# A change to a kernel

A Trainium2 kernel in raw Bass. Each change is traced through the code before it is run; then its result is given, and at the end why.

## The inputs

From the reference program:

~~~python
kernel_name = 'mk_cond_resid_d1_seqx_r4_b29770'
_drawn_inputs = setup_inputs
def setup_inputs(seed: int=0):
    np.random.seed(seed)
    _w = jnp.asarray
    def _rec_inputs():
        import jax
        import jax.numpy as jnp
        _rk = jax.random.key(seed)
        x = -0.000125 + 0.9999 * jax.random.normal(jax.random.fold_in(_rk, 1), (8, 256, 256), jnp.float32)
        _lenS = 256 - jax.random.randint(jax.random.fold_in(_rk, 7), (8,), 0, max(1, 256 // 4) + 1, jnp.int32)
        _lenS2 = 256 - jax.random.randint(jax.random.fold_in(_rk, 8), (8,), 0, max(1, 256 // 4) + 1, jnp.int32)
        cond_1024 = -0.00493535 + 1.00056 * jax.random.normal(jax.random.fold_in(_rk, 11), (8, 256), jnp.float32)
        return (x, cond_1024)
    x, cond_1024 = _rec_inputs()
    def _L0_cond_setup():
        import jax, jax.numpy as jnp
        import numpy as np
        def _lstm(x, h0, Wx, Wh, b):
            H = h0.shape[1]
            xW = jnp.einsum('ntd,dk->ntk', x, Wx) + b
            c0 = jnp.zeros_like(h0)
            def step(carry, xw_t):
                prev_h, prev_c = carry
                a = xw_t + prev_h @ Wh
                i = jax.nn.sigmoid(a[:, :H])
                f = jax.nn.sigmoid(a[:, H:2 * H])
                o = jax.nn.sigmoid(a[:, 2 * H:3 * H])
                g = jnp.tanh(a[:, 3 * H:])
                next_c = f * prev_c + i * g
                next_h = o * jnp.tanh(next_c)
                return ((next_h, next_c), next_h)
            _, hs = jax.lax.scan(step, (h0, c0), jnp.swapaxes(xW, 0, 1))
            return jnp.swapaxes(hs, 0, 1)
        key = jax.random.key(seed)
        k_x, k_h0, k_wx, k_wh = jax.random.split(key, 4)
        N, T, D, H = (64, 128, 256, 256)
        x = jax.random.normal(k_x, (N, T, D), dtype=jnp.float32)
        h0 = jax.random.normal(k_h0, (N, H), dtype=jnp.float32)
        Wx = jax.random.normal(k_wx, (D, 4 * H), dtype=jnp.float32) / jnp.sqrt(jnp.float32(D))
        Wh = jax.random.normal(k_wh, (H, 4 * H), dtype=jnp.float32) / jnp.sqrt(jnp.float32(H))
        b = jnp.zeros((4 * H,), dtype=jnp.float32)
        return {'x': x, 'h0': h0, 'Wx': Wx, 'Wh': Wh, 'b': b}
    _L0_cond_all = _L0_cond_setup()
    _L0_cond_in = {k: v for k, v in _L0_cond_all.items() if k in ('Wx', 'Wh', 'b')}
    del _L0_cond_all
    return {'x': x, 'cond_1024': cond_1024, 'L0_cond_Wx': _L0_cond_in['Wx'], 'L0_cond_Wh': _L0_cond_in['Wh'], 'L0_cond_b': _L0_cond_in['b']}
def setup_inputs(seed=0):
    import zlib
    import numpy as np
    out = dict(_drawn_inputs(seed))
    spreads = {'L0_cond_b': (0.0, 0.1)}
    factors = {'cond_1024': 4.727}
    for name, (base, spread) in spreads.items():
        noise = np.random.default_rng([zlib.crc32(name.encode()), seed]).standard_normal(out[name].shape)
        drawn = base * np.exp(spread * noise) if base else spread * noise
        out[name] = jnp.asarray(drawn.astype(out[name].dtype))
    for name, factor in factors.items():
        out[name] = (out[name] * factor).astype(out[name].dtype)
    return out
~~~

## The kernel

This version passes the check below.

~~~python
from contextlib import ExitStack
import concourse.bass as bass
from concourse import mybir
F32 = mybir.dt.float32
ALU = mybir.AluOpType
ACT = mybir.ActivationFunctionType
def lstm_residual_kernel(nc, x, cond, Wx, Wh, b, out):
    N, T, D = x.shape
    HID = cond.shape[1]
    P = 128
    U = 32
    NJ = P // U
    NC = HID // P
    NM = 4 * NC
    I, F, O, G = range(4)
    BLOCK = P // N
    NBLK = T // BLOCK
    BODY = 4
    NBODY = T // BODY
    QUAD = BODY * N
    PER = BLOCK // BODY
    W = QUAD
    LEAD = 2
    FIRST = BLOCK + LEAD
    BANKS = 6
    STEP = 2 * BANKS * N
    assert D == HID and NC == 2 and T % BLOCK == 0
    PLACE = {(F, 0): 0, (I, 0): 2, (G, 0): 3, (F, 1): 4, (I, 1): 6, (G, 1): 7, (O, 0): 8, (O, 1): 10}
    GAIN = {I: 1.0, F: 1.0, O: 1.0, G: 2.0}
    H_AT = NC * P
    H0_AT = NC * FIRST * N
    B_AT = H0_AT + NC * N
    x_steps = x.rearrange("n t d -> t n d")
    out_steps = out.rearrange("n t d -> t n d")
    with ExitStack() as ctx:
        def sb(name, shape, dt=F32):
            return ctx.enter_context(nc.sbuf_tensor(name, shape, dt))
        def pb(name):
            return ctx.enter_context(nc.psum_tensor(name, [P, 512], F32))
        def sem(name):
            return ctx.enter_context(nc.semaphore(name))
        wx = sb("wx", [P, NC, 4 * HID])
        wh = sb("wh", [P, NC, 4 * HID])
        wx_piece = [sb(f"wx_piece{s}", [P, P]) for s in range(BODY)]
        b_in = sb("b_in", [NM, P])
        bias = sb("bias", [P, NM])
        ident = sb("ident", [P, P])
        cond_in = sb("cond_in", [N, HID])
        x_first = sb("x_first", [P, D])
        x_lead = sb("x_lead", [LEAD * N, D])
        x_rows = sb("x_rows", [P, D])
        xT_first = sb("xT_first", [P, NC, FIRST * N])
        x_quad = sb("x_quad", [QUAD, D])
        xT = sb("xT", [P, NC, P])
        xT_next = sb("xT_next", [P, NC, P])
        signal = sb("signal", [1, T])
        xproj_first = sb("xproj_first", [P, FIRST, STEP])
        xproj = [sb(f"xproj{i}", [P, BLOCK, STEP]) for i in range(2)]
        y = sb("y", [QUAD, NBODY, D])
        h = sb("h", [P, NC, BODY, N])
        f_gate = sb("f_gate", [P, NC, N])
        o_gate = sb("o_gate", [P, NC, N])
        scan = sb("scan", [P, NC, 2, 3 * N])
        states = sb("states", [P, NC, 3 * N])
        tanh_c = sb("tanh_c", [P, NC, N])
        gates_ps = ctx.enter_context(nc.psum_tensor("gates_ps", [P, BANKS, 512], F32))
        proj_ps = pb("proj_ps")
        turn_ps = pb("turn_ps")
        def preact(t, bank, count):
            at = N * ((t - 1) % BODY)
            return gates_ps[:, bank, 0:2 * W].rearrange("p (g w) -> p g w", w=W)[:, 0:count, at:at + N]
        def scan_by(c):
            return scan[:, c, 0, :].rearrange("p (n e) -> p e n", e=3)
        def scan_add(c):
            return scan[:, c, 1, :].rearrange("p (n e) -> p e n", e=3)
        def i_and_g(c):
            flat = scan[:, c, :, :].rearrange("p k e -> p (k e)")
            return flat[:, 2:2 + 2 * (3 * N - 2)].rearrange("p (g e) -> p g e", g=2)[:, :, 0:3 * N - 2:3]
        def c_of(c):
            return states[:, c, :].rearrange("p (n e) -> p e n", e=3)[:, 2, :]
        def projected(t):
            if t < FIRST:
                return xproj_first[:, t, :]
            return xproj[(t - LEAD) // BLOCK % 2][:, (t - LEAD) % BLOCK, :]
        first_ps = [proj_ps, *(gates_ps[:, i, :] for i in range(BANKS)), turn_ps]
        FIRST_ORDER = (NM - 1, *range(NM - 1))
        BY_DVE, BY_ACT = FIRST_ORDER[0:NC * 2], FIRST_ORDER[NC * 2:NM]
        wx_loaded = [sem(f"wx_loaded{c}") for c in range(NC)]
        wh_loaded = sem("wh_loaded")
        b_loaded = sem("b_loaded")
        cond_loaded = sem("cond_loaded")
        x_first_loaded = sem("x_first_loaded")
        x_rows_loaded = sem("x_rows_loaded")
        x_quad_loaded = sem("x_quad_loaded")
        y_loaded = [sem(f"y_loaded{i}") for i in range(4)]
        piece_loaded = [sem(f"piece_loaded{s}") for s in range(BODY)]
        y_stored = sem("y_stored")
        ident_set = sem("ident_set")
        zeros_set = sem("zeros_set")
        bias_set = sem("bias_set")
        pads_set = sem("pads_set")
        wh_scaled = sem("wh_scaled")
        x_turned = sem("x_turned")
        xT_first_set = sem("xT_first_set")
        x_copied = sem("x_copied")
        piece_go = sem("piece_go")
        piece_done = sem("piece_done")
        xproj_ready = sem("xproj_ready")
        seeded = sem("seeded")
        f_done = [sem(f"f_done{c}") for c in range(NC)]
        ig_done = [sem(f"ig_done{c}") for c in range(NC)]
        o_done = [sem(f"o_done{c}") for c in range(NC)]
        f_ready = [sem(f"f_ready{c}") for c in range(NC)]
        scan_ready = [sem(f"scan_ready{c}") for c in range(NC)]
        c_ready = [sem(f"c_ready{c}") for c in range(NC)]
        factors_ready = [sem(f"factors_ready{c}") for c in range(NC)]
        h_ready = [sem(f"h_ready{c}") for c in range(NC)]
        h_turned = sem("h_turned")
        y_ready = sem("y_ready")
        block = ctx.enter_context(nc.Block())
        @block.sync
        def _(sp):
            def load_quad(g):
                t0 = FIRST + BLOCK + BODY * g
                t0, t1 = (t0, min(t0 + BODY, T)) if t0 < T else (T - BODY, T)
                sp.dma_start(x_quad[0:(t1 - t0) * N, :], x_steps[t0:t1]).then_inc(x_quad_loaded, 16)
            def load_y(w):
                sp.dma_start(y[:, w, :], x_steps[BODY * w:BODY * (w + 1)]).then_inc(y_loaded[w % 4], 16)
            def store_y(w):
                sp.wait_ge(y_ready, w + 1)
                sp.dma_start(out_steps[BODY * w:BODY * (w + 1)], y[:, w, :]).then_inc(y_stored, 16)
            def load_piece(i):
                m, c = divmod(i % (NM * NC), NC)
                sp.dma_start(wx_piece[i % BODY][:, :], Wx[P * c:P * (c + 1), P * m:P * (m + 1)]
                             ).then_inc(piece_loaded[i % BODY], 16)
            sp.dma_start(x_first[:, :], x_steps[0:BLOCK]).then_inc(x_first_loaded, 16)
            sp.dma_start(x_lead[:, :], x_steps[BLOCK:FIRST]).then_inc(x_first_loaded, 16)
            sp.dma_start(wx[:, 0, :], Wx[0:P, :]).then_inc(wx_loaded[0], 16)
            sp.dma_start(x_rows[:, :], x_steps[FIRST:FIRST + BLOCK]).then_inc(x_rows_loaded, 16)
            sp.dma_start(wh[:, 0, :], Wh[0:P, :]).then_inc(wh_loaded, 16)
            for i in range(BODY):
                load_piece(i)
            load_quad(0)
            load_y(0)
            load_y(1)
            for w in range(NBODY):
                for s in range(BODY):
                    t = BODY * w + s
                    if t + BODY < T:
                        sp.wait_ge(piece_done, NM + t + 1)
                        load_piece(t + BODY)
                    if s == 0 and w + 2 < NBODY:
                        load_y(w + 2)
                    if s == 2 and w > 0:
                        store_y(w - 1)
                    if s == 2 and w + 1 < NBODY:
                        sp.wait_ge(x_turned, w + 3)
                        load_quad(w + 1)
            store_y(NBODY - 1)
            sp.wait_ge(y_stored, 16 * NBODY)
        @block.gpsimd
        def _(pool):
            nc.gpsimd.memset(ident[:, :], 0.0).then_inc(ident_set, 1)
            pool.wait_ge(ident_set, 1)
            nc.gpsimd.affine_select(out=ident[:, :], in_=ident[:, :], compare_op=ALU.not_equal, fill=1.0,
                                    base=0, pattern=[[-1, P]], channel_multiplier=1).then_inc(ident_set, 1)
            for tile in (xproj_first, *xproj):
                nc.gpsimd.memset(tile[:, :, :], 0.0).then_inc(pads_set, 1)
            for w in range(NBODY):
                for s in range(BODY):
                    t = BODY * w + s
                    if s == 2:
                        pool.wait_ge(x_quad_loaded, 16 * (w + 1))
                        if w > 0:
                            pool.wait_ge(y_ready, w)
                    if t % NC == 0:
                        pool.wait_ge(xproj_ready, BLOCK + t)
                    pool.wait_ge(piece_loaded[s], 16 * (w + 1))
                    if t % BLOCK == 0:
                        pool.wait_ge(x_copied, t + 1)
                    if t % BLOCK == 0 and t > 0:
                        pool.wait_ge(piece_done, NM + t)
                        nc.gpsimd.tensor_copy(xT[:, :, :], xT_next[:, :, :]).then_inc(piece_go, 1)
                    else:
                        nc.gpsimd.memset(signal[:, t:t + 1], 0.0).then_inc(piece_go, 1)
        @block.scalar
        def _(act):
            act.dma_start(b_in[:, :], b.rearrange("(m p) -> m p", p=P)).then_inc(b_loaded, 16)
            act.dma_start(cond_in[:, :], cond[:, :]).then_inc(cond_loaded, 16)
            act.dma_start(wx[:, 1, :], Wx[P:2 * P, :]).then_inc(wx_loaded[1], 16)
            act.dma_start(wh[:, 1, :], Wh[P:2 * P, :]).then_inc(wh_loaded, 16)
            def seed(t, banks):
                if t == 0:
                    act.wait_ge(xproj_ready, BLOCK)
                elif t >= FIRST and (t - LEAD) % BLOCK == 0:
                    act.wait_ge(xproj_ready, BLOCK * ((t - LEAD) // BLOCK + 1))
                at = N * ((t - 1) % BODY)
                places = projected(t).rearrange("p (r g n) -> p r g n", g=2, n=N)
                return nc.scalar.copy(gates_ps[:, banks, 0:2 * W].rearrange("p r (g w) -> p r g w", w=W)[:, :, :, at:at + N],
                                      places[:, banks, :, :])
            def copy_quad(w):
                act.wait_ge(x_turned, w + 3)
                nc.scalar.copy(xT_next[:, :, QUAD * (w % PER):QUAD * (w % PER + 1)],
                               turn_ps[:, 0:NC * QUAD].rearrange("p (c r) -> p c r", c=NC)).then_inc(x_copied, BODY)
            early, late = slice(0, 3), slice(3, BANKS)
            def forget(t, c):
                act.wait_ge(f_done[c], t + 1)
                nc.scalar.activation(f_gate[:, c:c + 1, :], preact(t, 2 * c, 1), ACT.Sigmoid).then_inc(f_ready[c], 1)
            def enter(t, c):
                act.wait_ge(ig_done[c], t + 1)
                nc.scalar.activation(i_and_g(c), preact(t, 2 * c + 1, 2), ACT.Sigmoid).then_inc(scan_ready[c], 1)
            def output(t, c):
                act.wait_ge(o_done[c], t + 1)
                return nc.scalar.activation(o_gate[:, c:c + 1, :], preact(t, 4 + c, 1), ACT.Sigmoid)
            def cell(t, c):
                act.wait_ge(c_ready[c], t + 1)
                return nc.scalar.activation(tanh_c[:, c, :], c_of(c), ACT.Tanh)
            act.wait_ge(zeros_set, 1)
            nc.scalar.activation(o_gate[:, :, :], states[:, :, 0:N], ACT.Sigmoid)
            act.wait_ge(bias_set, 2)
            act.wait_ge(pads_set, 3)
            for m in BY_ACT:
                q, c = divmod(m, NC)
                at = N * PLACE[q, c]
                act.wait_ge(piece_done, FIRST_ORDER.index(m) + 1)
                nc.scalar.activation(xproj_first[:, :, at:at + N],
                                     first_ps[m][:, 0:FIRST * N].rearrange("p (t n) -> p t n", n=N), ACT.Identity,
                                     bias=bias[:, m:m + 1], scale=GAIN[q]).then_inc(xproj_ready, NC)
            seed(0, early)
            seed(0, late).then_inc(seeded, 1)
            for t in range(T):
                if t % BODY == BODY - 1:
                    copy_quad(t // BODY)
                forget(t, 0)
                enter(t, 0)
                forget(t, 1)
                if t + 1 < T:
                    seed(t + 1, early)
                enter(t, 1)
                cell(t, 0)
                output(t, 0).then_inc(factors_ready[0], 1)
                output(t, 1)
                cell(t, 1).then_inc(factors_ready[1], 1)
                if t + 1 < T:
                    seed(t + 1, late).then_inc(seeded, 1)
        @block.vector
        def _(dve):
            def copy_proj(count, m, to, steps, ps, start):
                q, c = divmod(m, NC)
                at = N * PLACE[q, c]
                dve.wait_ge(piece_done, count)
                return nc.vector.tensor_scalar(to[:, 0:steps, at:at + N],
                                               ps[:, start * N:(start + steps) * N].rearrange("p (t n) -> p t n", n=N),
                                               GAIN[q], bias[:, m:m + 1], ALU.mult, ALU.add)
            def add_x(w):
                dve.wait_ge(y_loaded[w % 4], 16 * (w // 4 + 1))
                dve.wait_ge(h_turned, NC * (w + 2))
                nc.vector.tensor_tensor(y[:, w, :], turn_ps[0:QUAD, H_AT:H_AT + D], y[:, w, :], ALU.add).then_inc(y_ready, 1)
            def step(t):
                def keep(c):
                    dve.wait_ge(f_ready[c], t + 1)
                    nc.vector.tensor_tensor(scan_add(c)[:, 2, :], f_gate[:, c, :], c_of(c), ALU.mult).then_inc(scan_ready[c], 1)
                def new_c(c):
                    dve.wait_ge(scan_ready[c], 2 * (t + 1))
                    nc.vector.tensor_tensor_scan(states[:, c, :], scan[:, c, 0, :], scan[:, c, 1, :], 0.0, ALU.mult, ALU.add
                                                 ).then_inc(c_ready[c], 1)
                def hidden(c):
                    dve.wait_ge(factors_ready[c], t + 1)
                    if t % BODY == 0:
                        dve.wait_ge(h_turned, NC * (t // BODY) + c + 1)
                    nc.vector.tensor_tensor(h[:, c, t % BODY, :], o_gate[:, c, :], tanh_c[:, c, :], ALU.mult
                                            ).then_inc(h_ready[c], 1)
                keep(0)
                new_c(0)
                keep(1)
                new_c(1)
                hidden(0)
                hidden(1)
            nc.vector.memset(states[:, :, :], 0.0).then_inc(zeros_set, 1)
            for c in range(NC):
                nc.vector.memset(scan_by(c)[:, 0, :], 0.0).then_inc(zeros_set, 1)
                nc.vector.memset(scan_by(c)[:, 1, :], 2.0).then_inc(zeros_set, 1)
                nc.vector.memset(scan_add(c)[:, 1, :], -1.0).then_inc(zeros_set, 1)
            nc.vector.memset(h[:, :, 0:BODY - 1, :], 0.0).then_inc(zeros_set, 1)
            dve.wait_ge(x_turned, 1)
            nc.vector.tensor_copy(xT_first[:, :, :].rearrange("p c r -> p (c r)"), turn_ps[:, 0:H0_AT]
                                  ).then_inc(xT_first_set, 1)
            nc.vector.tensor_scalar(bias[:, 0:NC * G], turn_ps[:, B_AT:B_AT + NC * G], GAIN[I], None, ALU.mult
                                    ).then_inc(bias_set, 1)
            nc.vector.tensor_scalar(bias[:, NC * G:NM], turn_ps[:, B_AT + NC * G:B_AT + NM], GAIN[G], None, ALU.mult
                                    ).then_inc(bias_set, 1)
            for c in range(NC):
                nc.vector.tensor_scalar(h[:, c, BODY - 1, :], turn_ps[:, H0_AT + N * c:H0_AT + N * (c + 1)], 1.0, None,
                                        ALU.mult).then_inc(h_ready[c], 1)
            dve.wait_ge(x_turned, 2)
            nc.vector.tensor_copy(xT[:, :, :].rearrange("p c r -> p (c r)"), turn_ps[:, H_AT:H_AT + NC * P]
                                  ).then_inc(x_copied, 1)
            dve.wait_ge(bias_set, 2)
            dve.wait_ge(zeros_set, 8)
            dve.wait_ge(pads_set, 3)
            for m in BY_DVE:
                copy_proj(FIRST_ORDER.index(m) + 1, m, xproj_first, FIRST, first_ps[m], 0).then_inc(xproj_ready, NC)
            dve.wait_ge(wh_loaded, 16 * NC)
            nc.vector.tensor_scalar(wh[:, :, G * HID:4 * HID], wh[:, :, G * HID:4 * HID], 2.0, None, ALU.mult
                                    ).then_inc(wh_scaled, 1)
            for k in range(NBLK):
                for s in range(BLOCK):
                    step(BLOCK * k + s)
                    if s % NC == NC - 1:
                        m = s // NC
                        copy_proj(NM + BLOCK * k + s + 1, m, xproj[(k + 1) % 2], BLOCK, proj_ps, 0).then_inc(xproj_ready, NC)
                    if s % BODY == 0 and (k or s):
                        add_x(PER * k + s // BODY - 1)
            add_x(NBODY - 1)
        @block.tensor
        def _(pe):
            def turn_x():
                for c in range(NC):
                    last = nc.tensor.transpose(turn_ps[:, H_AT + P * c:H_AT + P * (c + 1)], x_rows[:, P * c:P * (c + 1)], ident[:, :])
                last.then_inc(x_turned, 1)
            def turn_quad():
                for c in range(NC):
                    last = nc.tensor.transpose(turn_ps[:, QUAD * c:QUAD * (c + 1)], x_quad[:, P * c:P * (c + 1)],
                                               ident[0:QUAD, 0:QUAD])
                last.then_inc(x_turned, 1)
            def turn_h():
                for c in range(NC):
                    nc.tensor.transpose(turn_ps[0:QUAD, H_AT + P * c:H_AT + P * (c + 1)],
                                        h[:, c, :, :].rearrange("p t n -> p (t n)"), ident[:, :]).then_inc(h_turned, 1)
            def recur(c, q, to, z0=0, z1=BODY, cols=U):
                bank, at = PLACE[q, to] // 2, W * (PLACE[q, to] % 2) + N * z0
                for j in range(P // cols):
                    col = HID * q + P * to + cols * j
                    last = nc.tensor.matmul(gates_ps[cols * j:cols * (j + 1), bank, at:at + N * (z1 - z0)],
                                            wh[:, c, col:col + cols], h[:, c, z0:z1, :].rearrange("p t n -> p (t n)"),
                                            start=False, stop=(c == NC - 1), skip_group_check=True)
                return last
            def step(t, s):
                z = (s - 1) % BODY
                one = (z, z + 1)
                pe.wait_ge(h_ready[0], t + (s + 1))
                for q in (F, I, G):
                    recur(0, q, 0)
                recur(0, F, 1)
                pe.wait_ge(h_ready[1], t + (s + 1))
                recur(1, F, 0, *one).then_inc(f_done[0], 1)
                recur(1, I, 0, *one)
                recur(1, G, 0, *one).then_inc(ig_done[0], 1)
                recur(1, F, 1).then_inc(f_done[1], 1)
                pe.wait_ge(seeded, t + (s + 1))
                for q in (I, G):
                    recur(0, q, 1)
                recur(1, I, 1, *one)
                recur(1, G, 1, *one).then_inc(ig_done[1], 1)
                for c in range(NC):
                    last = recur(c, O, 0)
                last.then_inc(o_done[0], 1)
                recur(0, O, 1, *((1, BODY) if s == 0 else (0, s)))
                recur(1, O, 1).then_inc(o_done[1], 1)
                if s == 0:
                    turn_h()
                c = s % NC
                pe.wait_ge(piece_go, t + (s + 1))
                last = nc.tensor.matmul(proj_ps[:, 0:P], wx_piece[s][:, :], xT[:, c, :], start=(c == 0), stop=(c == NC - 1),
                                        skip_group_check=True)
                last.then_inc(piece_done, 1)
                if s == 2:
                    turn_quad()
            def warm_up(count):
                for _ in range(count):
                    nc.tensor.matmul(gates_ps[:, BANKS - 1, 0:P], ident[:, :], ident[:, :], start=True, stop=True)
            pe.wait_ge(ident_set, 2)
            warm_up(6)
            pe.wait_ge(x_first_loaded, 32)
            for c in range(NC):
                at = FIRST * N * c
                nc.tensor.transpose(turn_ps[:, at:at + P], x_first[:, P * c:P * (c + 1)], ident[:, :])
                nc.tensor.transpose(turn_ps[:, at + P:at + FIRST * N], x_lead[:, P * c:P * (c + 1)],
                                    ident[0:LEAD * N, 0:LEAD * N])
            pe.wait_ge(cond_loaded, 16)
            for c in range(NC):
                nc.tensor.transpose(turn_ps[:, H0_AT + N * c:H0_AT + N * (c + 1)], cond_in[:, P * c:P * (c + 1)],
                                    ident[0:N, 0:N])
            pe.wait_ge(b_loaded, 16)
            nc.tensor.transpose(turn_ps[:, B_AT:B_AT + NM], b_in[:, :], ident[0:NM, 0:NM]).then_inc(x_turned, 1)
            warm_up(3)
            pe.wait_ge(xT_first_set, 1)
            pe.wait_ge(bias_set, 2)
            for c in range(NC):
                pe.wait_ge(h_ready[c], 1)
            for c in range(NC):
                pe.wait_ge(wx_loaded[c], 16)
                for m in FIRST_ORDER:
                    last = nc.tensor.matmul(first_ps[m][:, 0:FIRST * N], wx[:, c, P * m:P * (m + 1)], xT_first[:, c, :],
                                            start=(c == 0), stop=(c == NC - 1), skip_group_check=True)
                    if c == NC - 1:
                        last.then_inc(piece_done, 1)
                    if c == NC - 1 and m == NM - 1:
                        pe.wait_ge(x_rows_loaded, 16)
                        turn_x()
            pe.wait_ge(xproj_ready, BLOCK)
            pe.wait_ge(wh_scaled, 1)
            pe.wait_ge(seeded, 1)
            pe.wait_ge(x_copied, 1)
            with pe.Fori(0, T, BODY) as t:
                for s in range(BODY):
                    step(t, s)
            for c in range(NC):
                pe.wait_ge(h_ready[c], T + 1)
            pe.wait_ge(x_copied, T + 1)
            turn_h()
_INS = ['x', 'cond_1024', 'L0_cond_Wx', 'L0_cond_Wh', 'L0_cond_b']
_OUTS = [((8, 256, 256), 'float32')]
def kernel(**inputs):
    import numpy as _np
    import concourse.bacc as _bacc
    from concourse import mybir as _mybir
    from concourse.bass_utils import run_bass_kernel_spmd as _run
    nc = _bacc.Bacc("TRN2", target_bir_lowering=False, num_devices=1)
    arrays, args = {}, []
    for name in _INS:
        a = _np.ascontiguousarray(inputs[name])
        arrays[f"in_{name}_dram"] = a
        args.append(nc.dram_tensor(f"in_{name}_dram", a.shape, _mybir.dt.from_np(a.dtype), kind="ExternalInput").ap())
    for i, (shape, dtype) in enumerate(_OUTS):
        dt = _mybir.dt.from_np(_np.dtype(dtype))
        args.append(nc.dram_tensor(f"out_{i}_dram", shape, dt, kind="ExternalOutput").ap())
    lstm_residual_kernel(nc, *args)
    r = _run(nc, [arrays], core_ids=[0])
    got = tuple(r.results[0][f"out_{i}_dram"] for i in range(len(_OUTS)))
    return got[0]
~~~

## The check

Each version is built for the chip and then run in the instruction-level simulator with its race detector on. The run must end, and the outputs must be finite and agree with the reference within bounds. A version can fail by a data race, a semaphore race, a deadlock, NaN or inf, wrong values, a read of memory that it has not written, or a refusal by the build. The simulator fills memory that was never written with NaN and refuses most reads of bytes that still belong to an earlier tile.

## Change 1, to the kernel above

~~~diff
--- before.py
+++ after.py
@@ -9,19 +9,18 @@
     HID = cond.shape[1]
     P = 128
     U = 32
-    NJ = P // U
+    NA = P // U
     NC = HID // P
     NM = 4 * NC
     I, F, O, G = range(4)
     BLOCK = P // N
     NBLK = T // BLOCK
     BODY = 4
-    NBODY = T // BODY
-    QUAD = BODY * N
-    PER = BLOCK // BODY
-    W = QUAD
-    LEAD = 2
+    W = BODY * N
+    LEAD = 4
     FIRST = BLOCK + LEAD
+    EACH = U // BLOCK
+    NQ = N // EACH
     BANKS = 6
     STEP = 2 * BANKS * N
     assert D == HID and NC == 2 and T % BLOCK == 0
@@ -31,7 +30,8 @@
     H0_AT = NC * FIRST * N
     B_AT = H0_AT + NC * N
     x_steps = x.rearrange("n t d -> t n d")
-    out_steps = out.rearrange("n t d -> t n d")
+    x_squares = x.rearrange("(q e) t (c a j) -> c a e t q j", e=EACH, c=NC, j=U)
+    out_squares = out.rearrange("(q e) t (c a j) -> c a e t q j", e=EACH, c=NC, j=U)
     with ExitStack() as ctx:
         def sb(name, shape, dt=F32):
             return ctx.enter_context(nc.sbuf_tensor(name, shape, dt))
@@ -50,13 +50,13 @@
         x_lead = sb("x_lead", [LEAD * N, D])
         x_rows = sb("x_rows", [P, D])
         xT_first = sb("xT_first", [P, NC, FIRST * N])
-        x_quad = sb("x_quad", [QUAD, D])
-        xT = sb("xT", [P, NC, P])
-        xT_next = sb("xT_next", [P, NC, P])
-        signal = sb("signal", [1, T])
+        rows = sb("rows", [P, NBLK + 1, NQ, NC, U])
+        xT = sb("xT", [P, NQ, NC, U])
+        hist = sb("hist", [P, NQ, NC, EACH, BLOCK])
+        h_rows = sb("h_rows", [P, NQ, NC, U])
+        signal = sb("signal", [1, NBLK])
         xproj_first = sb("xproj_first", [P, FIRST, STEP])
-        xproj = [sb(f"xproj{i}", [P, BLOCK, STEP]) for i in range(2)]
-        y = sb("y", [QUAD, NBODY, D])
+        xproj = [sb(f"xproj{i}", [P, BLOCK, STEP]) for i in range(3)]
         h = sb("h", [P, NC, BODY, N])
         f_gate = sb("f_gate", [P, NC, N])
         o_gate = sb("o_gate", [P, NC, N])
@@ -81,20 +81,20 @@
         def projected(t):
             if t < FIRST:
                 return xproj_first[:, t, :]
-            return xproj[(t - LEAD) // BLOCK % 2][:, (t - LEAD) % BLOCK, :]
+            return xproj[(t - LEAD) // BLOCK % 3][:, (t - LEAD) % BLOCK, :]
         first_ps = [proj_ps, *(gates_ps[:, i, :] for i in range(BANKS)), turn_ps]
         FIRST_ORDER = (NM - 1, *range(NM - 1))
         BY_DVE, BY_ACT = FIRST_ORDER[0:NC * 2], FIRST_ORDER[NC * 2:NM]
+        PARTS = NC * NA * EACH
         wx_loaded = [sem(f"wx_loaded{c}") for c in range(NC)]
         wh_loaded = sem("wh_loaded")
         b_loaded = sem("b_loaded")
         cond_loaded = sem("cond_loaded")
         x_first_loaded = sem("x_first_loaded")
         x_rows_loaded = sem("x_rows_loaded")
-        x_quad_loaded = sem("x_quad_loaded")
-        y_loaded = [sem(f"y_loaded{i}") for i in range(4)]
-        piece_loaded = [sem(f"piece_loaded{s}") for s in range(BODY)]
-        y_stored = sem("y_stored")
+        rows_loaded = [sem(f"rows_loaded{i}") for i in range(3)]
+        rows_stored = sem("rows_stored")
+        edges_set = sem("edges_set")
         ident_set = sem("ident_set")
         zeros_set = sem("zeros_set")
         bias_set = sem("bias_set")
@@ -102,7 +102,7 @@
         wh_scaled = sem("wh_scaled")
         x_turned = sem("x_turned")
         xT_first_set = sem("xT_first_set")
-        x_copied = sem("x_copied")
+        xT_set = sem("xT_set")
         piece_go = sem("piece_go")
         piece_done = sem("piece_done")
         xproj_ready = sem("xproj_ready")
@@ -115,79 +115,74 @@
         c_ready = [sem(f"c_ready{c}") for c in range(NC)]
         factors_ready = [sem(f"factors_ready{c}") for c in range(NC)]
         h_ready = [sem(f"h_ready{c}") for c in range(NC)]
+        hist_ready = sem("hist_ready")
         h_turned = sem("h_turned")
-        y_ready = sem("y_ready")
+        rows_ready = sem("rows_ready")
         block = ctx.enter_context(nc.Block())
         @block.sync
         def _(sp):
-            def load_quad(g):
-                t0 = FIRST + BLOCK + BODY * g
-                t0, t1 = (t0, min(t0 + BODY, T)) if t0 < T else (T - BODY, T)
-                sp.dma_start(x_quad[0:(t1 - t0) * N, :], x_steps[t0:t1]).then_inc(x_quad_loaded, 16)
-            def load_y(w):
-                sp.dma_start(y[:, w, :], x_steps[BODY * w:BODY * (w + 1)]).then_inc(y_loaded[w % 4], 16)
-            def store_y(w):
-                sp.wait_ge(y_ready, w + 1)
-                sp.dma_start(out_steps[BODY * w:BODY * (w + 1)], y[:, w, :]).then_inc(y_stored, 16)
-            def load_piece(i):
-                m, c = divmod(i % (NM * NC), NC)
-                sp.dma_start(wx_piece[i % BODY][:, :], Wx[P * c:P * (c + 1), P * m:P * (m + 1)]
-                             ).then_inc(piece_loaded[i % BODY], 16)
+            def part(blk, i):
+                c, i = divmod(i, NA * EACH)
+                a, e = divmod(i, EACH)
+                t0 = LEAD + BLOCK * (blk - 1)
+                lo, hi = max(t0, 0), min(t0 + BLOCK, T)
+                p0 = U * a + BLOCK * e
+                return (c, a, e, slice(lo, hi)), rows[p0 + lo - t0:p0 + hi - t0, blk, :, c, :]
+            def load_rows(blk, i):
+                where, tile = part(blk, i)
+                sp.dma_start(tile, x_squares[where]).then_inc(rows_loaded[blk % 3], 16)
+            def store_rows(blk, i):
+                where, tile = part(blk, i)
+                sp.dma_start(out_squares[where], tile).then_inc(rows_stored, 16)
             sp.dma_start(x_first[:, :], x_steps[0:BLOCK]).then_inc(x_first_loaded, 16)
-            sp.dma_start(x_lead[:, :], x_steps[BLOCK:FIRST]).then_inc(x_first_loaded, 16)
-            sp.dma_start(wx[:, 0, :], Wx[0:P, :]).then_inc(wx_loaded[0], 16)
-            sp.dma_start(x_rows[:, :], x_steps[FIRST:FIRST + BLOCK]).then_inc(x_rows_loaded, 16)
+            sp.dma_start(b_in[:, :], b.rearrange("(m p) -> m p", p=P)).then_inc(b_loaded, 16)
+            sp.dma_start(cond_in[:, :], cond[:, :]).then_inc(cond_loaded, 16)
             sp.dma_start(wh[:, 0, :], Wh[0:P, :]).then_inc(wh_loaded, 16)
-            for i in range(BODY):
-                load_piece(i)
-            load_quad(0)
-            load_y(0)
-            load_y(1)
-            for w in range(NBODY):
-                for s in range(BODY):
-                    t = BODY * w + s
-                    if t + BODY < T:
-                        sp.wait_ge(piece_done, NM + t + 1)
-                        load_piece(t + BODY)
-                    if s == 0 and w + 2 < NBODY:
-                        load_y(w + 2)
-                    if s == 2 and w > 0:
-                        store_y(w - 1)
-                    if s == 2 and w + 1 < NBODY:
-                        sp.wait_ge(x_turned, w + 3)
-                        load_quad(w + 1)
-            store_y(NBODY - 1)
-            sp.wait_ge(y_stored, 16 * NBODY)
+            sp.dma_start(x_rows[:, :], x[:, FIRST:FIRST + BLOCK, :]).then_inc(x_rows_loaded, 16)
+            sp.wait_ge(edges_set, 2)
+            for i in range(PARTS):
+                load_rows(0, i)
+            for k in range(NBLK):
+                for s in range(BLOCK):
+                    sp.wait_ge(piece_done, NM + BLOCK * k + s + 1)
+                    for blk in (1, 2, 3) if k == 0 else (k + 3,):
+                        if blk <= NBLK:
+                            load_rows(blk, s)
+                    if s >= BLOCK // 2:
+                        sp.wait_ge(rows_ready, k + 1)
+                        for i in range(2):
+                            store_rows(k, 2 * s - BLOCK + i)
+            sp.wait_ge(rows_ready, NBLK + 1)
+            for i in range(PARTS):
+                store_rows(NBLK, i)
+            sp.wait_ge(rows_stored, 16 * PARTS * (NBLK + 1))
         @block.gpsimd
         def _(pool):
             nc.gpsimd.memset(ident[:, :], 0.0).then_inc(ident_set, 1)
             pool.wait_ge(ident_set, 1)
             nc.gpsimd.affine_select(out=ident[:, :], in_=ident[:, :], compare_op=ALU.not_equal, fill=1.0,
                                     base=0, pattern=[[-1, P]], channel_multiplier=1).then_inc(ident_set, 1)
+            for blk in (0, NBLK):
+                nc.gpsimd.memset(rows[:, blk, :, :, :], 0.0).then_inc(edges_set, 1)
             for tile in (xproj_first, *xproj):
                 nc.gpsimd.memset(tile[:, :, :], 0.0).then_inc(pads_set, 1)
-            for w in range(NBODY):
-                for s in range(BODY):
-                    t = BODY * w + s
-                    if s == 2:
-                        pool.wait_ge(x_quad_loaded, 16 * (w + 1))
-                        if w > 0:
-                            pool.wait_ge(y_ready, w)
-                    if t % NC == 0:
-                        pool.wait_ge(xproj_ready, BLOCK + t)
-                    pool.wait_ge(piece_loaded[s], 16 * (w + 1))
-                    if t % BLOCK == 0:
-                        pool.wait_ge(x_copied, t + 1)
-                    if t % BLOCK == 0 and t > 0:
-                        pool.wait_ge(piece_done, NM + t)
-                        nc.gpsimd.tensor_copy(xT[:, :, :], xT_next[:, :, :]).then_inc(piece_go, 1)
-                    else:
-                        nc.gpsimd.memset(signal[:, t:t + 1], 0.0).then_inc(piece_go, 1)
+            for c in range(NC):
+                pool.wait_ge(wx_loaded[c], 16)
+            for t in range(T):
+                if t % NC == 0:
+                    pool.wait_ge(xproj_ready, BLOCK + t)
+                m, c = divmod(t % (NM * NC), NC)
+                copied = nc.gpsimd.tensor_copy(wx_piece[t % BODY][:, :], wx[:, c, P * m:P * (m + 1)])
+                if t % BLOCK == 0:
+                    pool.wait_ge(xT_set, min(t // BLOCK + 1, NBLK - 1))
+                    nc.gpsimd.memset(signal[:, t // BLOCK:t // BLOCK + 1], 0.0).then_inc(piece_go, 1)
+                else:
+                    copied.then_inc(piece_go, 1)
         @block.scalar
         def _(act):
-            act.dma_start(b_in[:, :], b.rearrange("(m p) -> m p", p=P)).then_inc(b_loaded, 16)
-            act.dma_start(cond_in[:, :], cond[:, :]).then_inc(cond_loaded, 16)
-            act.dma_start(wx[:, 1, :], Wx[P:2 * P, :]).then_inc(wx_loaded[1], 16)
+            act.dma_start(x_lead[:, :], x_steps[BLOCK:FIRST]).then_inc(x_first_loaded, 16)
+            for c in range(NC):
+                act.dma_start(wx[:, c, :], Wx[P * c:P * (c + 1), :]).then_inc(wx_loaded[c], 16)
             act.dma_start(wh[:, 1, :], Wh[P:2 * P, :]).then_inc(wh_loaded, 16)
             def seed(t, banks):
                 if t == 0:
@@ -198,10 +193,16 @@
                 places = projected(t).rearrange("p (r g n) -> p r g n", g=2, n=N)
                 return nc.scalar.copy(gates_ps[:, banks, 0:2 * W].rearrange("p r (g w) -> p r g w", w=W)[:, :, :, at:at + N],
                                       places[:, banks, :, :])
-            def copy_quad(w):
-                act.wait_ge(x_turned, w + 3)
-                nc.scalar.copy(xT_next[:, :, QUAD * (w % PER):QUAD * (w % PER + 1)],
-                               turn_ps[:, 0:NC * QUAD].rearrange("p (c r) -> p c r", c=NC)).then_inc(x_copied, BODY)
+            def keep_h(group):
+                for c in range(NC):
+                    act.wait_ge(h_ready[c], BODY * (group + 1) + 1)
+                at = (BODY * group - LEAD) % BLOCK
+                if at == 0:
+                    act.wait_ge(h_turned, (BODY * group - LEAD) // BLOCK + 1)
+                for c in range(NC):
+                    last = nc.scalar.copy(hist[:, :, c, :, at:at + BODY],
+                                          h[:, c, :, :].rearrange("p t (q e) -> p q e t", q=NQ))
+                last.then_inc(hist_ready, 1)
             early, late = slice(0, 3), slice(3, BANKS)
             def forget(t, c):
                 act.wait_ge(f_done[c], t + 1)
@@ -229,8 +230,8 @@
             seed(0, early)
             seed(0, late).then_inc(seeded, 1)
             for t in range(T):
-                if t % BODY == BODY - 1:
-                    copy_quad(t // BODY)
+                if t and t % BODY == 0:
+                    keep_h(t // BODY - 1)
                 forget(t, 0)
                 enter(t, 0)
                 forget(t, 1)
@@ -243,19 +244,33 @@
                 cell(t, 1).then_inc(factors_ready[1], 1)
                 if t + 1 < T:
                     seed(t + 1, late).then_inc(seeded, 1)
+            keep_h(T // BODY - 1)
         @block.vector
         def _(dve):
-            def copy_proj(count, m, to, steps, ps, start):
+            def copy_proj(count, m, tile, ps):
                 q, c = divmod(m, NC)
                 at = N * PLACE[q, c]
+                to = tile[:, :, at:at + N]
+                if tile is xproj_first:
+                    ps = ps.rearrange("p (t n) -> p t n", n=N)
+                else:
+                    to, ps = to.rearrange("p t n -> p n t"), ps.rearrange("p (n t) -> p n t", n=N)
                 dve.wait_ge(piece_done, count)
-                return nc.vector.tensor_scalar(to[:, 0:steps, at:at + N],
-                                               ps[:, start * N:(start + steps) * N].rearrange("p (t n) -> p t n", n=N),
-                                               GAIN[q], bias[:, m:m + 1], ALU.mult, ALU.add)
-            def add_x(w):
-                dve.wait_ge(y_loaded[w % 4], 16 * (w // 4 + 1))
-                dve.wait_ge(h_turned, NC * (w + 2))
-                nc.vector.tensor_tensor(y[:, w, :], turn_ps[0:QUAD, H_AT:H_AT + D], y[:, w, :], ALU.add).then_inc(y_ready, 1)
+                return nc.vector.tensor_scalar(to, ps, GAIN[q], bias[:, m:m + 1], ALU.mult, ALU.add)
+            def squares(tile):
+                return tile.rearrange("p q c i -> p (q c i)")
+            def turn_x(blk):
+                dve.wait_ge(rows_loaded[blk % 3], 16 * PARTS * (blk // 3 + 1))
+                nc.vector.transpose(squares(xT[:, :, :, :]), squares(rows[:, blk, :, :, :])).then_inc(xT_set, 1)
+            def turn_h(blk):
+                dve.wait_ge(hist_ready, BLOCK // BODY * blk + 1 if blk < NBLK else T // BODY)
+                nc.vector.transpose(squares(h_rows[:, :, :, :]), hist[:, :, :, :, :].rearrange("p q c e t -> p (q c e t)")
+                                    ).then_inc(h_turned, 1)
+            def add_h(blk):
+                dve.wait_ge(rows_loaded[blk % 3], 16 * PARTS * (blk // 3 + 1))
+                dve.wait_ge(h_turned, blk + 1)
+                nc.vector.tensor_tensor(squares(rows[:, blk, :, :, :]), squares(h_rows[:, :, :, :]),
+                                        squares(rows[:, blk, :, :, :]), ALU.add).then_inc(rows_ready, 1)
             def step(t):
                 def keep(c):
                     dve.wait_ge(f_ready[c], t + 1)
@@ -266,8 +281,8 @@
                                                  ).then_inc(c_ready[c], 1)
                 def hidden(c):
                     dve.wait_ge(factors_ready[c], t + 1)
-                    if t % BODY == 0:
-                        dve.wait_ge(h_turned, NC * (t // BODY) + c + 1)
+                    if t % BODY == 0 and t > 0:
+                        dve.wait_ge(hist_ready, t // BODY)
                     nc.vector.tensor_tensor(h[:, c, t % BODY, :], o_gate[:, c, :], tanh_c[:, c, :], ALU.mult
                                             ).then_inc(h_ready[c], 1)
                 keep(0)
@@ -281,6 +296,7 @@
                 nc.vector.memset(scan_by(c)[:, 0, :], 0.0).then_inc(zeros_set, 1)
                 nc.vector.memset(scan_by(c)[:, 1, :], 2.0).then_inc(zeros_set, 1)
                 nc.vector.memset(scan_add(c)[:, 1, :], -1.0).then_inc(zeros_set, 1)
+            nc.vector.memset(hist[:, :, :, :, :], 0.0).then_inc(zeros_set, 1)
             nc.vector.memset(h[:, :, 0:BODY - 1, :], 0.0).then_inc(zeros_set, 1)
             dve.wait_ge(x_turned, 1)
             nc.vector.tensor_copy(xT_first[:, :, :].rearrange("p c r -> p (c r)"), turn_ps[:, 0:H0_AT]
@@ -293,13 +309,14 @@
                 nc.vector.tensor_scalar(h[:, c, BODY - 1, :], turn_ps[:, H0_AT + N * c:H0_AT + N * (c + 1)], 1.0, None,
                                         ALU.mult).then_inc(h_ready[c], 1)
             dve.wait_ge(x_turned, 2)
-            nc.vector.tensor_copy(xT[:, :, :].rearrange("p c r -> p (c r)"), turn_ps[:, H_AT:H_AT + NC * P]
-                                  ).then_inc(x_copied, 1)
+            nc.vector.tensor_copy(xT[:, :, :, :].rearrange("p q c i -> p c q i"),
+                                  turn_ps[:, H_AT:H_AT + NC * P].rearrange("p (c q i) -> p c q i", c=NC, q=NQ)
+                                  ).then_inc(xT_set, 1)
             dve.wait_ge(bias_set, 2)
-            dve.wait_ge(zeros_set, 8)
+            dve.wait_ge(zeros_set, 9)
             dve.wait_ge(pads_set, 3)
             for m in BY_DVE:
-                copy_proj(FIRST_ORDER.index(m) + 1, m, xproj_first, FIRST, first_ps[m], 0).then_inc(xproj_ready, NC)
+                copy_proj(FIRST_ORDER.index(m) + 1, m, xproj_first, first_ps[m][:, 0:FIRST * N]).then_inc(xproj_ready, NC)
             dve.wait_ge(wh_loaded, 16 * NC)
             nc.vector.tensor_scalar(wh[:, :, G * HID:4 * HID], wh[:, :, G * HID:4 * HID], 2.0, None, ALU.mult
                                     ).then_inc(wh_scaled, 1)
@@ -308,31 +325,27 @@
                     step(BLOCK * k + s)
                     if s % NC == NC - 1:
                         m = s // NC
-                        copy_proj(NM + BLOCK * k + s + 1, m, xproj[(k + 1) % 2], BLOCK, proj_ps, 0).then_inc(xproj_ready, NC)
-                    if s % BODY == 0 and (k or s):
-                        add_x(PER * k + s // BODY - 1)
-            add_x(NBODY - 1)
+                        copy_proj(NM + BLOCK * k + s + 1, m, xproj[(k + 1) % 3], proj_ps[:, 0:P]).then_inc(xproj_ready, NC)
+                    if s == BLOCK - 1 and k + 3 <= NBLK:
+                        turn_x(k + 3)
+                    if s == 4:
+                        turn_h(k)
+                    if s == 6:
+                        add_h(k)
+            turn_h(NBLK)
+            add_h(NBLK)
         @block.tensor
         def _(pe):
             def turn_x():
                 for c in range(NC):
                     last = nc.tensor.transpose(turn_ps[:, H_AT + P * c:H_AT + P * (c + 1)], x_rows[:, P * c:P * (c + 1)], ident[:, :])
                 last.then_inc(x_turned, 1)
-            def turn_quad():
-                for c in range(NC):
-                    last = nc.tensor.transpose(turn_ps[:, QUAD * c:QUAD * (c + 1)], x_quad[:, P * c:P * (c + 1)],
-                                               ident[0:QUAD, 0:QUAD])
-                last.then_inc(x_turned, 1)
-            def turn_h():
-                for c in range(NC):
-                    nc.tensor.transpose(turn_ps[0:QUAD, H_AT + P * c:H_AT + P * (c + 1)],
-                                        h[:, c, :, :].rearrange("p t n -> p (t n)"), ident[:, :]).then_inc(h_turned, 1)
-            def recur(c, q, to, z0=0, z1=BODY, cols=U):
+            def recur(c, q, to, z0=0, z1=BODY):
                 bank, at = PLACE[q, to] // 2, W * (PLACE[q, to] % 2) + N * z0
-                for j in range(P // cols):
-                    col = HID * q + P * to + cols * j
-                    last = nc.tensor.matmul(gates_ps[cols * j:cols * (j + 1), bank, at:at + N * (z1 - z0)],
-                                            wh[:, c, col:col + cols], h[:, c, z0:z1, :].rearrange("p t n -> p (t n)"),
+                for a in range(NA):
+                    col = HID * q + P * to + U * a
+                    last = nc.tensor.matmul(gates_ps[U * a:U * (a + 1), bank, at:at + N * (z1 - z0)],
+                                            wh[:, c, col:col + U], h[:, c, z0:z1, :].rearrange("p t n -> p (t n)"),
                                             start=False, stop=(c == NC - 1), skip_group_check=True)
                 return last
             def step(t, s):
@@ -357,15 +370,11 @@
                 last.then_inc(o_done[0], 1)
                 recur(0, O, 1, *((1, BODY) if s == 0 else (0, s)))
                 recur(1, O, 1).then_inc(o_done[1], 1)
-                if s == 0:
-                    turn_h()
                 c = s % NC
                 pe.wait_ge(piece_go, t + (s + 1))
-                last = nc.tensor.matmul(proj_ps[:, 0:P], wx_piece[s][:, :], xT[:, c, :], start=(c == 0), stop=(c == NC - 1),
+                last = nc.tensor.matmul(proj_ps[:, 0:P], wx_piece[s][:, :], xT[:, :, c, :], start=(c == 0), stop=(c == NC - 1),
                                         skip_group_check=True)
                 last.then_inc(piece_done, 1)
-                if s == 2:
-                    turn_quad()
             def warm_up(count):
                 for _ in range(count):
                     nc.tensor.matmul(gates_ps[:, BANKS - 1, 0:P], ident[:, :], ident[:, :], start=True, stop=True)
@@ -401,14 +410,9 @@
             pe.wait_ge(xproj_ready, BLOCK)
             pe.wait_ge(wh_scaled, 1)
             pe.wait_ge(seeded, 1)
-            pe.wait_ge(x_copied, 1)
             with pe.Fori(0, T, BODY) as t:
                 for s in range(BODY):
                     step(t, s)
-            for c in range(NC):
-                pe.wait_ge(h_ready[c], T + 1)
-            pe.wait_ge(x_copied, T + 1)
-            turn_h()
 _INS = ['x', 'cond_1024', 'L0_cond_Wx', 'L0_cond_Wh', 'L0_cond_b']
 _OUTS = [((8, 256, 256), 'float32')]
 def kernel(**inputs):
~~~

### Trace

1. The hunks, in order.
- Constants: `NA` = 4, W = 32, LEAD 2 to 4, FIRST = 20, EACH = 2, NQ = 4. H0_AT = 320 and B_AT = 336.
- Views: `x_squares` and `out_squares` replace `out_steps`.
- Buffers: `rows`, `hist`, `h_rows` and a third `xproj` arrive. `x_quad`, `xT_next` and `y` leave, and xT is reshaped.
- Semaphores: `rows_loaded[3]`, `rows_stored`, `edges_set`, `xT_set`, `hist_ready` and `rows_ready` are new.
- SP: block loads and stores in 16 parts.
- Pool: edge memsets, four pad memsets, and wx_piece copied from wx.
- ACT: x_lead and wx loads, and `keep_h` in place of `copy_quad`.
- DVE: 32x32 transposes `turn_x` and `turn_h`, and `add_h`.
- PE: `turn_quad`, `turn_h` and the tail are removed, and the rhs becomes `xT[:, :, c, :]`.

2. Start-up PSUM. turn_ps holds 2*160 columns of x, h0 at 320:336 and b at 336:344, all below 512. `x_lead` has 32 rows and uses `ident[0:32, 0:32]`. The first projection m=7 writes 0:160 of turn_ps and `turn_x` later writes 256:512. PE has waited for xT_first_set, bias_set 2 and both h_ready before that. DVE waits `x_turned` 2 before it reads again. This closes.

3. Does the layout agree? A DVE transpose works on 32x32 blocks, as the Trainium skill's "VectorE: DVE Perf Modes" says. `part` places x[2q+e, t, 128c+32a+j] at rows[32a+16e+t-t0, q, c, j]. The transpose gives xT[32a+j, q, c, 16e+t-t0], so the partition is the feature inside chunk c. The rhs column is 32q+16e+t = 16n+t, which matches `"p (n t) -> p n t"`. The first xT comes from `x[:, FIRST:FIRST+BLOCK, :]`, also n-major, through `"p (c q i) -> p c q i"`. The rhs has free shape [4,32] against 128 output columns, the same count. Values agree.

4. Block numbers. Rows block b starts at 16b-12: b=0 holds t=0..3 at offsets 12..15, b=1 holds 4..19, and b=16 holds 244..255. Projection in loop k serves t=20+16k onward, which is rows block k+2. At the end of loop k, `turn_x(k + 3)` prepares block (k+1)+2. For k=0 this is t=36..51, as k=1 needs. k=13 turns block 16, making xT_set = 15. Pool waits min(k+1, 15), so k=15 does not hang. Its projection is never seeded.

5. Is xproj reused too early? Loop k writes xproj[(k+1)%3] during steps 16k..16k+15. The block formerly there, k-2, is read for steps up to 16(k-2)+19 = 16k-13. Seeds for those are finished. At t=20 the seed wait is xproj_ready 32, which is 16 plus loop 0's 16. At t=244 it is 256, reached after k=14. This closes.

6. pads_set now gets four increments while ACT and DVE wait for 3. Which tile is left out? It is xproj[2], first written by DVE in k=1. Before that write, DVE waits piece_done, which PE gives after piece_go from later Pool instructions. The Trainium skill's "GPSIMD Engine Reference" says each core works through its share in turn and an instruction completes only when all eight cores are done, so those later completions cover the memset. zeros_set counts 1+6+1+1 = 9, matching the wait.

7. Pool's wx_piece copies. At even t Pool waits xproj_ready 16+t, which needs the pair t-2, t-1 evacuated by DVE. PE's read of slot t%4 at t-4 is therefore over. At t=0 the copy has no increment of its own, but the following signal memset on the same engine carries piece_go; the completion argument of step 6 applies. Both wx halves are waited for.

8. History. keep_h(0) needs h_ready 5, reached after step 3. It writes hist offsets 12..15. At t=4 `hidden` waits hist_ready 1 before it overwrites h slot 0. turn_h(0) runs after step 4 with hist_ready 1. keep_h(1) waits h_turned 1 before writing offset 0. Group 5 waits 2, group 61 waits 16, and turn_h(16) waits 64. The hist memset covers block 0's unused offsets. No cycle appears.

9. Edges and stores. SP waits edges_set 2 before any rows load, and only the four or twelve valid partitions of each edge part are loaded and stored. add_h waits h_turned. Stores in s=8..15 issue parts 0..15 after rows_ready k+1. The final wait is 16*16*17 = 4352. `turn_x(k+3)` needs part 15 of block k+3, issued after piece_done NM+16k+16, which PE gives without waiting for DVE's transpose. No deadlock. SBUF loses y's 65536 bytes and gains less.

10. Can `rows_loaded` tell its blocks apart? The increment is `.then_inc(rows_loaded[blk % 3], 16)`. Block 0 issues 16 DMAs on rows_loaded[0], worth 256. In k=0, s=0 SP waits only `piece_done` 9 and runs `for blk in (1, 2, 3)`, so block 3 part 0 increments the same rows_loaded[0]. Up to s=5 it adds five more parts, and rows_ready 1 is first asked for at s=8.

11. add_h(0), after step 6, executes `dve.wait_ge(rows_loaded[blk % 3], 16 * PARTS * (blk // 3 + 1))` with value 256. Has anyone seen block 0 landed before block 3 was issued? The piece_done chain goes PE, piece_go, Pool, xT_set 1, and that xT came from x_rows. No wait on rows_loaded is in it. turn_x(3), with value 512, comes later. So 15 DMAs of block 0 plus one of block 3 can make 256.

12. Does the shared SP queue order them? The Trainium skill's "DMA: Bandwidth & Descriptors" says completion is not FIFO per issuing engine and warns that two in-flight DMAs sharing a semaphore can let the lower threshold pass early. Block 0's parts have 4 partitions (k=4) and block 3's have 16, so their engine sets differ as well. Nothing closes the question.

13. Other blocks. Block 1 is loaded in k=0, block 4 in k=1, and add_h(1) waits 256 on rows_loaded[1]. No turn_x(1) exists, and likewise no turn_x(2) for 2 and 5. From k=3 on, turn_x(k) has already waited for the same value, and xT_set carries that to SP before block k+3 loads. Only the first three blocks have no `turn_x` of their own.

14. Weighing. Arithmetic, layout and other waits hold. In practice block 0's small loads probably land long before step 0 ends, so values should be right. By happens-before, however, the wait for 256 can be met by different DMA increments, first at add_h(0). The consequent data hazard on rows[:, 0] is met through that same wait. The forecast is a semaphore race, with the remaining chance resting on how the detector treats same-queue DMAs.

Verdict before the run: it fails with a semaphore race (chance of passing: 36 in 100).

### Result

The version failed with a semaphore race.

~~~text
SemaphoreRace: DVE (I-6476) waits for semaphore $107 rows_loaded0 >= 256, which can be met by SP (I-58) (incremented it to 16), SP (I-59) (incremented it to 32), SP (I-60) (incremented it to 48), SP (I-61) (incremented it to 64), SP (I-62) (incremented it to 80), SP (I-63) (incremented it to 96), SP (I-64) (incremented it to 112), SP (I-65) (incremented it to 128), SP (I-66) (incremented it to 144), SP (I-67) (incremented it to 160), SP (I-68) (incremented it to 176), SP (I-69) (incremented it to 192), SP (I-70) (incremented it to 208), SP (I-71) (incremented it to 224), SP (I-72) (incremented it to 240), SP (I-73) (incremented it to 256) and also by SP (I-64) (incremented it to 112), SP (I-65) (incremented it to 128), SP (I-66) (incremented it to 144), SP (I-67) (incremented it to 160), SP (I-68) (incremented it to 176), SP (I-69) (incremented it to 192), SP (I-70) (incremented it to 20
~~~

## Trying a fix

Steps 10, 11 and 13 found it: I-58 to I-73 are block 0's 16 parts, worth 256 on rows_loaded0. The cut alternative starts at I-64; block 3 parts likely replace six. Blocks 1 and 2 also share their semaphores with later blocks, so SP waits before each sharer.

~~~diff
--- before.py
+++ after.py
@@ -146,4 +146,6 @@
                 for s in range(BLOCK):
                     sp.wait_ge(piece_done, NM + BLOCK * k + s + 1)
+                    if s == 0 and k < 3:
+                        sp.wait_ge(rows_loaded[k], 16 * PARTS)
                     for blk in (1, 2, 3) if k == 0 else (k + 3,):
                         if blk <= NBLK:
~~~

Blocks 3, 4 and 5 now issue only after blocks 0, 1 and 2 reached 256, so their increments are ordered after the counted ones. The awaited parts are all issued earlier, hence no deadlock; later blocks are ordered through xT_set. No memory is added. The remaining risk is a hidden second fault, such as Pool's uncounted copy at t = 0 or the fourth pads_set increment. Chance of passing: 73 in 100.

The patched version passed the check.

The run confirms that the added waits order blocks 0, 1 and 2 ahead of their sharers, though not on a chip. The six replaced increments were a guess at left-out text. The patch cures the fault. It gives up the overlap of block 0's loads with the first loads of blocks 1, 2 and 3; a wait placed just before block 3's own load would spare blocks 1 and 2.

## Why change 1 failed

By the page that step 12 cites, two DMAs in flight on one semaphore can meet a wait before the earlier data lands. Before the change, `load_y(w + 2)` reused the semaphore of `load_y(w - 2)` only after a `piece_done` that needs DVE work placed after `add_x(w - 2)`. A chip is exposed: `add_h(0)` could read `rows` before x lands, or a late load could overwrite the sum.

The trace in hindsight. The forecast was right. Steps 10 to 12 decided it: the shared index, the 256 in `add_h(0)`, a `piece_done` chain without any wait on `rows_loaded`, and no completion order on the SP queue. Step 10 stopped its count at s=5, which gives six parts of block 3. Parts up to s=7 can be issued before `add_h(0)`, since PE's step 8 is the first that needs DVE work placed after `add_h(0)`: `h_ready` 9 from step 7, and, through Pool's `xproj_ready` wait at t=8, the copy after step 7. The result settles step 14's doubt about how the detector treats DMAs of one queue. Step 13's pairs 1/4 and 2/5 still share a semaphore in the patched version, and SP's waits at k = 1 and k = 2 order them. Its pass also bears out steps 6 and 7 on `pads_set` and the copy at t=0, as far as the check goes.

To carry over. When loads of several blocks rotate over a few DMA semaphores, check for each reuse that some wait for the earlier block's full count is ordered before the later block is issued. Check the first blocks separately: here blocks 0, 1 and 2 have no `turn_x`, and its wait is what protects the steady state.
